# Conditioned residual stack: LoRA, masked skill layer, MoE, expert MLP

A Trainium2 kernel in raw Bass, and a series of changes to it. Each change is traced through the code, then its result is given.

The kernel folds the LoRA layer and the masked skill layer of each batch into one matrix `m`, applies it to the transposed tokens, then runs four groups of gated MLP units: for each batch a shared expert and two chosen experts, then for each batch one chosen expert with biases. Each fp32 operand of the token and MLP products is split into a high and a low F32R part, and each of these products is taken as three matmuls. The sync queue loads weights into two raw slots, the scalar engine makes the high parts, GpSimd and the vector engine make the low parts, and the tensor engine accumulates in eight PSUM banks. `banks[0:4]` hold token transposes and accumulators, `banks[4]` and `banks[5]` hold gate and up results, and `tp_ps` holds the skill sum of batch 1, products and transposes. All ordering between engines is by explicit semaphores whose counts are computed from unit and step numbers.

## The inputs

The reference program's inputs, by name, type and shape:

~~~text
x: float32 [2, 1024, 256]
cond_8: float32 [2, 8]
L0_cond_W_base: float32 [256, 256]
L0_cond_b_base: float32 [256]
L0_cond_As: float32 [8, 16, 256]
L0_cond_Bs: float32 [8, 256, 16]
L1_cond_weight: float32 [8, 256, 256]
L1_cond_mask: float32 [256, 256]
L1_cond_bias: float32 [256]
L2_cond_skill_gate: float32 [8, 256, 1024]
L2_cond_skill_up: float32 [8, 256, 1024]
L2_cond_skill_down: float32 [8, 1024, 256]
L2_cond_shared_gate: float32 [256, 1024]
L2_cond_shared_up: float32 [256, 1024]
L2_cond_shared_down: float32 [1024, 256]
L3_cond_W_up: float32 [8, 512, 256]
L3_cond_b_up: float32 [8, 512]
L3_cond_W_gate: float32 [8, 512, 256]
L3_cond_b_gate: float32 [8, 512]
L3_cond_W_down: float32 [8, 256, 512]
L3_cond_b_down: float32 [8, 256]
~~~

## The kernel

This version passes the check below.

~~~python
from contextlib import ExitStack
import concourse.bass as bass
from concourse import mybir
F32 = mybir.dt.float32
F32R = mybir.dt.float32r
U32 = mybir.dt.uint32
ALU = mybir.AluOpType
ACT = mybir.ActivationFunctionType
P = 128
MOVE = 512
LORA_SCALING = 32.0 / 16.0
MOE_SCALE = 1.0 / 12.0
def cond_residual_stack(nc, x, cond, w_base, b_base, lora_a, lora_b, l1_w, l1_mask, l1_bias,
                        moe_gate, moe_up, moe_down, sh_gate, sh_up, sh_down,
                        w_up, b_up, w_gate, b_gate, w_down, b_down, out):
    B, T, D = x.shape
    G = cond.shape[1]
    R = lora_a.shape[1]
    KD = D // P
    TB = T // P
    CH = T // MOVE
    TC = MOVE // P
    UPQ = 4
    QW = UPQ * P
    QPP = moe_gate.shape[2] // QW
    UPP = QPP * UPQ
    PASSES = 3
    L3U = w_up.shape[1] // P
    G2U = PASSES * UPP
    UNIT0 = [0, G2U, 2 * G2U, 2 * G2U + L3U, 2 * G2U + 2 * L3U]
    END = [CH * u for u in UNIT0[1:]]
    assert (KD, CH, B, L3U, QPP, G * R) == (2, 2, 2, UPQ, 2, P)
    SLOT = 3 * 16
    x_t = x.rearrange("b (t p) d -> p b t d", p=P)
    out_t = out.rearrange("b (t p) d -> p b t d", p=P)
    with ExitStack() as ctx:
        def sb(name, shape, dt=F32):
            return ctx.enter_context(nc.sbuf_tensor(name, shape, dt))
        def sem(name):
            return ctx.enter_context(nc.semaphore(name))
        x_f = sb("x_f", [P, KD, B * T])
        x_hi = sb("x_hi", [P, KD, B * T], F32R)
        x_lo = sb("x_lo", [P, KD, B * T], F32R)
        x_nat = sb("x_nat", [P, B, TB, D])
        g_f = sb("g_f", [P, 2, MOVE])
        h_f = sb("h_f", [P, 2, MOVE])
        h_hi = sb("h_hi", [P, 2, MOVE], F32R)
        h_lo = sb("h_lo", [P, 2, MOVE], F32R)
        raw_gu = sb("raw_gu", [P, QPP, 2, KD, QW])
        raw_dn = sb("raw_dn", [P, QPP, UPQ, D])
        gu_hi = sb("gu_hi", [P, 2, 2 * KD, P], F32R)
        gu_lo = sb("gu_lo", [P, 2, 2 * KD, P], F32R)
        dn_hi = sb("dn_hi", [P, 2, D], F32R)
        dn_lo = sb("dn_lo", [P, 2, D], F32R)
        l3_w = sb("l3_w", [P, B, L3U, 2 * KD * P + D])
        l1_nat = sb("l1_nat", [P, G, KD, D])
        diag = sb("diag", [P, G, P])
        w1_nat = sb("w1_nat", [P, KD, D])
        l3_ug = l1_nat[:, :, :, :].rearrange("p (b a h) k d -> p b a (h k) d", b=B, a=2)
        l3_dn = sb("l3_dn", [P, B, KD, L3U * P])
        ident = sb("ident", [P, P])
        bs_nat = sb("bs_nat", [P, KD, G, R])
        bs_t = sb("bs_t", [P, D])
        as_nat = sb("as_nat", [P, D])
        as_w = sb("as_w", [P, B, D])
        wb = sb("wb", [P, KD, D])
        mask_nat = sb("mask_nat", [P, KD, D])
        mask_t = sb("mask_t", [P, KD, D])
        w0i = sb("w0i", [P, KD, B, D])
        w1it = sb("w1it", [P, KD, B, D])
        m_hi = sb("m_hi", [P, B, KD, D], F32R)
        m_lo = sb("m_lo", [P, B, KD, D], F32R)
        b0_col = sb("b0_col", [P, KD])
        b1_col = sb("b1_col", [P, KD])
        b_eff = sb("b_eff", [P, B, KD])
        cond_r = sb("cond_r", [P, B, G])
        cond_er = sb("cond_er", [P, B])
        lora_s = sb("lora_s", [P, B])
        top_v = sb("top_v", [P, B, 8])
        top_i = sb("top_i", [P, B, 8], U32)
        neg_m = sb("neg_m", [P, B])
        top_e = sb("top_e", [P, B, 8])
        r_sum = sb("r_sum", [P, B])
        r_inv = sb("r_inv", [P, B])
        top_p = sb("top_p", [P, B, 2])
        w_raw = sb("w_raw", [P, B, 2])
        w_part = sb("w_part", [P, B, 2])
        w_pass = sb("w_pass", [P, B, PASSES])
        bu_col = sb("bu_col", [P, B, L3U])
        bg_col = sb("bg_col", [P, B, L3U])
        bd_col = sb("bd_col", [P, B, KD])
        banks = [ctx.enter_context(nc.psum_tensor(f"bank{n}", [P, MOVE], F32)) for n in range(8)]
        acc = banks[0:4]
        act_ps, lin_ps = banks[4], banks[5]
        tp_ps = banks[6:8]
        s_cond, s_er, s_bs, s_as, s_wb, s_mask, s_b0, s_b1 = (
            sem(n) for n in ("cond_in", "er_in", "bs_in", "as_in", "wb_in", "mask_in", "b0_in", "b1_in"))
        s_x = [[sem(f"x_in{b}{c}") for c in range(CH)] for b in range(B)]
        s_l1 = [sem(f"l1_in{n}") for n in range(G // 2)]
        s_raw = [sem(f"raw_in{n}") for n in range(QPP)]
        s_l3 = [sem(f"l3_in{b}") for b in range(B)]
        s_bias = [sem(f"l3_bias_in{b}") for b in range(B)]
        zeroed, ident_ok, diag_ok, wbi_ok, loras_ok, asw_ok = (
            sem(n) for n in ("zeroed", "ident_ok", "diag_ok", "wbi_ok", "loras_ok", "asw_ok"))
        w1n_sum, w1n_masked, w1n_ok, w1t_tp = (sem(n) for n in ("w1n_sum", "w1n_masked", "w1n_ok", "w1t_tp"))
        bst_tp, bst_ok, maskt_tp, maskt_ok = (sem(n) for n in ("bst_tp", "bst_ok", "maskt_tp", "maskt_ok"))
        xt_tp, xt_hi, xt_lo = (sem(n) for n in ("xt_tp", "xt_hi", "xt_lo"))
        w0_mm, w0_ok, w1_mm, w1_masked, w1_ok, w1b_ok, warm = (
            sem(n) for n in ("w0_mm", "w0_ok", "w1_mm", "w1_masked", "w1_ok", "w1b_ok", "warm"))
        m_mm, mhi_ok, mlo_ok, be_mm, be_ok = (sem(n) for n in ("m_mm", "mhi_ok", "mlo_ok", "be_mm", "be_ok"))
        x2_mm, x2_f, x2_hi, x2_lo = (sem(n) for n in ("x2_mm", "x2_f", "x2_hi", "x2_lo"))
        r_max, r_idx, r_neg, r_exp, r_inv_ok, r_p, r_s2, r_w = (
            sem(n) for n in ("r_max", "r_idx", "r_neg", "r_exp", "r_inv_ok", "r_p", "r_s2", "r_w"))
        guhi_ok, gulo_ok, dnhi_ok, dnlo_ok = (sem(n) for n in ("guhi_ok", "gulo_ok", "dnhi_ok", "dnlo_ok"))
        act_mm, lin_mm, g_ok, h_ok, hhi_ok, hlo_ok, down_mm = (
            sem(n) for n in ("act_mm", "lin_mm", "g_ok", "h_ok", "hhi_ok", "hlo_ok", "down_mm"))
        acc_out = sem("acc_out")
        x3_hi, x3_lo = sem("x3_hi"), sem("x3_lo")
        l3_tp, l3_ok = sem("l3_tp"), sem("l3_ok")
        out_tp = [sem(f"out_tp{n}") for n in range(2)]
        out_ok = [sem(f"out_ok{n}") for n in range(2)]
        stored = sem("stored")
        block = ctx.enter_context(nc.Block())
        def tokens(b, c):
            return slice(b * T + c * MOVE, b * T + (c + 1) * MOVE)
        def xt_bank(b, c, k):
            return banks[2 * k + c] if b == 0 else tp_ps[k]
        x2_bank = xt_bank
        def m_bank(b):
            return banks[5] if b == 0 else tp_ps[0]
        def be_bank(b):
            return banks[4] if b == 0 else tp_ps[1]
        def l2_unit(j):
            return j // UPQ, j % UPQ
        @block.sync
        def _(sp):
            sp.dma_start(cond_r[:, :, :], bass.AP(cond.tensor, 0, [[0, P], [G, B], [1, G]])).then_inc(s_cond, 16)
            def load_l1(n):
                sp.dma_start(l1_nat[:, 2 * n:2 * n + 2, :, :].rearrange("p g k d -> p (g k) d"),
                             l1_w[2 * n:2 * n + 2, :, :].rearrange("g (k p) d -> p (g k) d", p=P)
                             ).then_inc(s_l1[n], 16)
            def load_x(b, c):
                sp.dma_start(x_nat[:, b, c * TC:(c + 1) * TC, :], x_t[:, b, c * TC:(c + 1) * TC, :]
                             ).then_inc(s_x[b][c], 16)
            load_l1(0)
            for k in range(KD):
                sp.dma_start(bs_nat[:, k, :, :], lora_b[:, k * P:(k + 1) * P, :].rearrange("e p r -> p e r")
                             ).then_inc(s_bs, 16)
            load_l1(1)
            with nc.allow_non_contiguous_dma(reason="columns"):
                for b in range(B):
                    sp.dma_start(cond_er[:, b:b + 1], bass.AP(cond.tensor, b * G, [[1, G], [0, R], [1, 1]])
                                 ).then_inc(s_er, 16)
            sp.dma_start(as_nat[:, :], lora_a.rearrange("e r c -> (e r) c")).then_inc(s_as, 16)
            load_l1(2)
            load_l1(3)
            sp.dma_start(mask_nat[:, :, :], l1_mask.rearrange("(k p) d -> p k d", p=P)).then_inc(s_mask, 16)
            sp.dma_start(wb[:, :, :], w_base.rearrange("(k p) d -> p k d", p=P)).then_inc(s_wb, 16)
            load_x(0, 0)
            load_x(0, 1)
            with nc.allow_non_contiguous_dma(reason="columns"):
                sp.dma_start(b0_col[:, :], b_base.rearrange("(k p) -> p k", p=P)).then_inc(s_b0, 16)
                sp.dma_start(b1_col[:, :], l1_bias.rearrange("(k p) -> p k", p=P)).then_inc(s_b1, 16)
            def load_quad(slot, gate, up, down):
                cols = slice(slot * QW, (slot + 1) * QW)
                for a, w in ((0, gate), (1, up)):
                    sp.dma_start(raw_gu[:, slot, a, :, :],
                                 w[:, cols].rearrange("(k p) c -> p k c", p=P)).then_inc(s_raw[slot], 16)
                sp.dma_start(raw_dn[:, slot, :, :],
                             down[cols, :].rearrange("(j p) d -> p j d", p=P)).then_inc(s_raw[slot], 16)
            for slot in range(QPP):
                load_quad(slot, sh_gate, sh_up, sh_down)
            for c in range(CH):
                load_x(1, c)
            def load_l3(b):
                e = sp.value_load(top_i[0:1, b, 0:1], min_val=0, max_val=G - 1)
                for a, w in ((0, w_up), (1, w_gate)):
                    sp.dma_start(l3_ug[:, b, a, :, :],
                                 w[bass.ds(e, 1), :, :].rearrange("o (j p) d -> p (o j) d", p=P)
                                 ).then_inc(s_l3[b], 16)
                sp.dma_start(l3_dn[:, b, :, :],
                             w_down[bass.ds(e, 1), :, :].rearrange("o (m p) h -> p (o m) h", p=P)
                             ).then_inc(s_l3[b], 16)
                with nc.allow_non_contiguous_dma(reason="bias columns"):
                    for col, v in ((bu_col, b_up), (bg_col, b_gate), (bd_col, b_down)):
                        sp.dma_start(col[:, b, :], v[bass.ds(e, 1), :].rearrange("o (j p) -> p (o j)", p=P)
                                     ).then_inc(s_bias[b], 16)
            sp.wait_ge(r_idx, B)
            sp.wait_ge(w1n_sum, G)
            sp.wait_ge(w1_mm, KD)
            for b in range(B):
                load_l3(b)
            def freed(q):
                sp.wait_ge(gulo_ok, (q - QPP + 1) * UPQ)
                sp.wait_ge(dnlo_ok, (q - QPP + 1) * UPQ)
            for b in range(B):
                if b:
                    for slot in range(QPP):
                        freed(b * PASSES * QPP + slot)
                        load_quad(slot, sh_gate, sh_up, sh_down)
                with sp.Fori(0, PASSES - 1) as k:
                    e = sp.value_load(top_i[0:1, b, bass.ds(k, 1)], min_val=0, max_val=G - 1)
                    for slot in range(QPP):
                        freed(k * QPP + (b * PASSES + 1) * QPP + slot)
                        cols = slice(slot * QW, (slot + 1) * QW)
                        for a, w in ((0, moe_gate), (1, moe_up)):
                            sp.dma_start(raw_gu[:, slot, a, :, :],
                                         w[bass.ds(e, 1), :, cols].rearrange("o (k p) c -> p (o k) c", p=P)
                                         ).then_inc(s_raw[slot], 16)
                        sp.dma_start(raw_dn[:, slot, :, :],
                                     moe_down[bass.ds(e, 1), cols, :].rearrange("o (j p) d -> p (o j) d", p=P)
                                     ).then_inc(s_raw[slot], 16)
            for b in range(B):
                for c in range(CH):
                    for n in range(2):
                        sp.wait_ge(out_ok[n], b * CH + c + 1)
                        t0 = c * TC + 2 * n
                        sp.dma_start(out_t[:, b, t0:t0 + 2, :], x_nat[:, b, t0:t0 + 2, :]).then_inc(stored, 16)
            sp.wait_ge(stored, 16 * B * CH * 2)
        @block.gpsimd
        def _(pool):
            nc.gpsimd.memset(ident[:, :], 0.0).then_inc(zeroed, 1)
            pool.wait_ge(zeroed, 1)
            nc.gpsimd.affine_select(out=ident[:, :], in_=ident[:, :], compare_op=ALU.not_equal, fill=1.0,
                                    base=0, pattern=[[-1, P]], channel_multiplier=1).then_inc(ident_ok, 1)
            def split_lo(v, slot, gu_src, dn_src):
                pool.wait_ge(guhi_ok, v + 1)
                nc.gpsimd.tensor_tensor(gu_lo[:, slot, :, :], gu_src, gu_hi[:, slot, :, :].bitcast(F32),
                                        ALU.subtract).then_inc(gulo_ok, 1)
                pool.wait_ge(dnhi_ok, v + 1)
                nc.gpsimd.tensor_tensor(dn_lo[:, slot, :], dn_src, dn_hi[:, slot, :].bitcast(F32),
                                        ALU.subtract).then_inc(dnlo_ok, 1)
            def x3_low(b):
                for c in range(CH):
                    for m in range(KD):
                        pool.wait_ge(x3_hi, (b * CH + c) * KD + m + 1)
                        nc.gpsimd.tensor_tensor(x_lo[:, m, tokens(b, c)], x_f[:, m, tokens(b, c)],
                                                x_hi[:, m, tokens(b, c)].bitcast(F32),
                                                ALU.subtract).then_inc(x3_lo, 1)
            def l2_passes(first, last):
                with pool.Fori(first, last) as p:
                    for q in range(QPP):
                        for j in range(UPQ):
                            split_lo(p * UPP + q * UPQ + j, j % 2,
                                     raw_gu[:, q, :, :, j * P:(j + 1) * P].rearrange("p a k c -> p (a k) c"),
                                     raw_dn[:, q, j, :])
            l2_passes(0, PASSES + 1)
            x3_low(0)
            l2_passes(PASSES + 1, 2 * PASSES)
            for b in range(B):
                for j in range(L3U):
                    split_lo(UNIT0[2 + b] + j, j % 2,
                             l3_w[:, b, j, 0:2 * KD * P].rearrange("p (a c) -> p a c", c=P),
                             l3_w[:, b, j, 2 * KD * P:])
                    if b == 0 and j == 2:
                        x3_low(1)
        @block.scalar
        def _(act):
            act.wait_ge(ident_ok, 1)
            act.wait_ge(s_cond, 16)
            for g in range(G):
                nc.scalar.activation(diag[:, g, :], ident[:, :], ACT.Copy, scale=cond_r[:, 1, g:g + 1]
                                     ).then_inc(diag_ok, 1)
            for b in range(B):
                act.wait_ge(r_neg, b + 1)
                nc.scalar.activation(top_e[:, b, :], top_v[:, b, :], ACT.Exp, bias=neg_m[:, b:b + 1],
                                     accum_out=r_sum[:, b:b + 1]).then_inc(r_exp, 1)
            nc.scalar.activation(g_f[:, 0, 0:8], top_v[:, 0, :], ACT.Gelu_apprx_tanh).then_inc(warm, 1)
            act.wait_ge(s_er, 32)
            nc.scalar.activation(lora_s[:, :], cond_er[:, :], ACT.Copy, scale=LORA_SCALING).then_inc(loras_ok, 1)
            act.wait_ge(loras_ok, 1)
            act.wait_ge(s_as, 16)
            for b in range(B):
                nc.scalar.activation(as_w[:, b, :], as_nat[:, :], ACT.Copy, scale=lora_s[:, b:b + 1]
                                     ).then_inc(asw_ok, 1)
            act.wait_ge(bst_tp, 1)
            nc.scalar.activation(bs_t[:, :], banks[5][:, 0:D], ACT.Copy).then_inc(bst_ok, 1)
            act.wait_ge(maskt_tp, 1)
            nc.scalar.activation(mask_t[:, :, :].rearrange("p k d -> p (k d)"), banks[4][:, :], ACT.Copy
                                 ).then_inc(maskt_ok, 1)
            def xt_high(b, c):
                for k in range(KD):
                    act.wait_ge(xt_tp, (b * CH + c) * KD + k + 1)
                    nc.scalar.activation(x_hi[:, k, tokens(b, c)], xt_bank(b, c, k)[:, :], ACT.Copy
                                         ).then_inc(xt_hi, 1)
            def m_high(b):
                act.wait_ge(m_mm, b + 1)
                nc.scalar.activation(m_hi[:, b, :, :], m_bank(b)[:, :].rearrange("p (k d) -> p k d", k=KD),
                                     ACT.Copy).then_inc(mhi_ok, 1)
            def x2_high(b, c):
                for m in range(KD):
                    act.wait_ge(x2_f, (b * CH + c) * KD + m + 1)
                    nc.scalar.activation(x_hi[:, m, tokens(b, c)], x_f[:, m, tokens(b, c)], ACT.Copy
                                         ).then_inc(x2_hi, 1)
            xt_high(0, 0)
            act.wait_ge(w1t_tp, 1)
            nc.scalar.activation(w1it[:, :, 0, :], banks[4][:, :].rearrange("p (k d) -> p k d", k=KD), ACT.Copy
                                 ).then_inc(w1_ok, 1)
            xt_high(0, 1)
            def split_gu(v, slot, src, loaded, count):
                act.wait_ge(loaded, count)
                if not isinstance(v, int) or v >= 2:
                    act.wait_ge(lin_mm, CH * v - CH)
                nc.scalar.activation(gu_hi[:, slot, :, :], src, ACT.Copy).then_inc(guhi_ok, 1)
            def split_dn(v, slot, src, loaded, count):
                act.wait_ge(loaded, count)
                if not isinstance(v, int) or v >= 2:
                    act.wait_ge(down_mm, CH * v - CH)
                nc.scalar.activation(dn_hi[:, slot, :], src, ACT.Copy).then_inc(dnhi_ok, 1)
            def l2_gu(p, j):
                q, u = l2_unit(j)
                split_gu(p * UPP + j, j % 2, raw_gu[:, q, :, :, u * P:(u + 1) * P].rearrange("p a k c -> p (a k) c"),
                         s_raw[q], p * SLOT + SLOT)
            def l2_dn(p, j):
                q, u = l2_unit(j)
                split_dn(p * UPP + j, j % 2, raw_dn[:, q, u, :], s_raw[q], p * SLOT + SLOT)
            def l3_gu(b, j):
                split_gu(UNIT0[2 + b] + j, j % 2,
                         l3_w[:, b, j, 0:2 * KD * P].rearrange("p (a c) -> p a c", c=P),
                         l3_ok, 2 * (b * L3U + j) + 2)
            def l3_dn(b, j):
                split_dn(UNIT0[2 + b] + j, j % 2, l3_w[:, b, j, 2 * KD * P:], l3_ok, 2 * (b * L3U + j) + 2)
            m_high(0)
            l2_gu(0, 0)
            l2_dn(0, 0)
            x2_high(0, 0)
            l2_gu(0, 1)
            x2_high(0, 1)
            start = [lambda: m_high(1), lambda: xt_high(1, 0), lambda: xt_high(1, 1),
                     lambda: x2_high(1, 0), lambda: x2_high(1, 1)]
            def step(s, c, func, bias):
                act.wait_ge(act_mm, s + 1)
                nc.scalar.activation(g_f[:, c, :], act_ps[:, :], func, bias=bias).then_inc(g_ok, 1)
                act.wait_ge(h_ok, s + 1)
                if not isinstance(s, int) or s >= 2:
                    act.wait_ge(down_mm, s - 1)
                nc.scalar.activation(h_hi[:, c, :], h_f[:, c, :], ACT.Copy).then_inc(hhi_ok, 1)
            def l3_evac(b, j):
                half = 3 * P
                for n in range(2):
                    act.wait_ge(l3_tp, 2 * (b * L3U + j) + n + 1)
                    nc.scalar.activation(l3_w[:, b, j, n * half:(n + 1) * half], tp_ps[n][:, 0:half], ACT.Copy
                                         ).then_inc(l3_ok, 1)
            def x3_high(b, c):
                for m in range(KD):
                    act.wait_ge(acc_out, (b * CH + c) * KD + m + 1)
                    nc.scalar.activation(x_hi[:, m, tokens(b, c)], x_f[:, m, tokens(b, c)], ACT.Copy
                                         ).then_inc(x3_hi, 1)
            def l2_pass(p, begins=None, last=False, between=()):
                for j in range(UPP):
                    for c in range(CH):
                        step(p * UPP * CH + j * CH + c, c, ACT.Gelu_apprx_tanh, 0.0)
                        s = j * CH + c
                        if s < len(between):
                            between[s]()
                        if begins is not None and s < L3U:
                            l3_evac(begins, s)
                            if 1 <= s <= CH:
                                x3_high(begins, s - 1)
                        if c == 0:
                            if j + 1 < UPP:
                                l2_dn(p, j + 1)
                            elif last:
                                l3_dn(0, 0)
                            else:
                                l2_dn(p + 1, 0)
                        elif j + 2 < UPP:
                            l2_gu(p, j + 2)
                        elif last:
                            l3_gu(0, j + 2 - UPP)
                        else:
                            l2_gu(p + 1, j + 2 - UPP)
            l2_pass(0, between=start)
            with act.Fori(1, PASSES) as p:
                l2_pass(p)
            l2_pass(PASSES, begins=0)
            for p in range(PASSES + 1, 2 * PASSES):
                l2_pass(p, last=p == 2 * PASSES - 1)
            def out_copy(b, c, n=0):
                act.wait_ge(out_tp[n], b * CH + c + 1)
                t0 = c * TC + 2 * n
                nc.scalar.activation(x_nat[:, b, t0:t0 + 2, :].rearrange("p t d -> p (t d)"),
                                     tp_ps[n][:, :], ACT.Copy).then_inc(out_ok[n], 1)
            for b in range(B):
                act.wait_ge(s_bias[b], 48)
                for j in range(L3U):
                    for c in range(CH):
                        s = j * CH + c
                        step(CH * UNIT0[2 + b] + s, c, ACT.Silu, bu_col[:, b, j:j + 1])
                        if b == 0 and s < L3U:
                            l3_evac(1, s)
                            if 1 <= s <= CH:
                                x3_high(1, s - 1)
                        if b == 1 and 1 <= s <= CH:
                            out_copy(0, s - 1)
                        nb, nj = (b, j + 1 + c) if j + 1 + c < L3U else (b + 1, j + 1 + c - L3U)
                        if nb < B:
                            (l3_gu if c else l3_dn)(nb, nj)
            out_copy(1, 0)
            out_copy(1, 0, n=1)
            out_copy(1, 1)
        @block.tensor
        def _(pe):
            pe.wait_ge(ident_ok, 1)
            def w1_sum(g):
                pe.wait_ge(s_l1[g // 2], 16)
                pe.wait_ge(diag_ok, g + 1)
                for k in range(KD):
                    for o in range(KD):
                        mm = nc.tensor.matmul(tp_ps[k][:, o * P:(o + 1) * P], l1_nat[:, g, o, k * P:(k + 1) * P],
                                              diag[:, g, :], start=(g == 0 and o == 0), stop=(g == G - 1),
                                              skip_group_check=True)
                    if g == G - 1:
                        mm.then_inc(w1_mm, 1)
            for g in range(4):
                w1_sum(g)
            pe.wait_ge(s_bs, 32)
            for k in range(KD):
                mm = nc.tensor.transpose(banks[5][:, k * P:(k + 1) * P],
                                         bs_nat[:, k, :, :].rearrange("p e r -> p (e r)"), ident[:, :])
            mm.then_inc(bst_tp, 1)
            for g in range(4, 6):
                w1_sum(g)
            pe.wait_ge(s_mask, 16)
            for k in range(KD):
                for o in range(KD):
                    mm = nc.tensor.transpose(banks[4][:, k * D + o * P:k * D + (o + 1) * P],
                                             mask_nat[:, o, k * P:(k + 1) * P], ident[:, :])
            mm.then_inc(maskt_tp, 1)
            pe.wait_ge(bst_ok, 1)
            pe.wait_ge(asw_ok, B)
            for k in range(KD):
                nc.tensor.matmul(banks[2 * k + 1][:, :], bs_t[:, k * P:(k + 1) * P],
                                 as_w[:, :, :].rearrange("p b c -> p (b c)"), start=True, stop=True
                                 ).then_inc(w0_mm, 1)
            def xt(b, c):
                pe.wait_ge(s_x[b][c], 16)
                for k in range(KD):
                    for t in range(TC):
                        mm = nc.tensor.transpose(xt_bank(b, c, k)[:, t * P:(t + 1) * P],
                                                 x_nat[:, b, c * TC + t, k * P:(k + 1) * P], ident[:, :])
                    mm.then_inc(xt_tp, 1)
            def m_product(b):
                for cb in range(KD):
                    for k in range(KD):
                        mm = nc.tensor.matmul(m_bank(b)[:, cb * D:(cb + 1) * D],
                                              w0i[:, k, b, cb * P:(cb + 1) * P], w1it[:, k, b, :],
                                              start=(k == 0), stop=(k == KD - 1), skip_group_check=True)
                mm.then_inc(m_mm, 1)
                for m in range(KD):
                    for k in range(KD):
                        mm = nc.tensor.matmul(be_bank(b)[:, m:m + 1],
                                              w1it[:, k, b, m * P:(m + 1) * P], b0_col[:, k:k + 1],
                                              start=(k == 0), stop=(k == KD - 1), skip_group_check=True)
                mm.then_inc(be_mm, 1)
            def x2(b, c):
                pe.wait_ge(xt_lo, (b * CH + c + 1) * KD)
                pe.wait_ge(mhi_ok, b + 1)
                for m in range(KD):
                    n = 0
                    for w, y in ((m_hi, x_hi), (m_lo, x_hi), (m_hi, x_lo)):
                        if m == 0 and w is m_lo:
                            pe.wait_ge(mlo_ok, b + 1)
                        for k in range(KD):
                            mm = nc.tensor.matmul(x2_bank(b, c, m)[:, :], w[:, b, k, m * P:(m + 1) * P],
                                                  y[:, k, tokens(b, c)], start=(n == 0),
                                                  stop=(n == 3 * KD - 1))
                            n += 1
                    mm.then_inc(x2_mm, 1)
            xt(0, 0)
            pe.wait_ge(w1n_ok, KD)
            pe.wait_ge(maskt_ok, 1)
            for k in range(KD):
                for o in range(KD):
                    mm = nc.tensor.transpose(banks[4][:, k * D + o * P:k * D + (o + 1) * P],
                                             w1_nat[:, o, k * P:(k + 1) * P], ident[:, :])
            mm.then_inc(w1t_tp, 1)
            pe.wait_ge(w0_ok, KD * B)
            xt(0, 1)
            pe.wait_ge(s_b0, 16)
            pe.wait_ge(w1_ok, 1)
            m_product(0)
            for g in range(6, G):
                w1_sum(g)
            for c in range(CH):
                x2(0, c)
            def start_before(i):
                if i == 0:
                    pe.wait_ge(w1b_ok, KD)
                    m_product(1)
                elif i <= CH:
                    pe.wait_ge(mlo_ok, B)
                    pe.wait_ge(be_ok, B)
                    pe.wait_ge(xt_lo, (CH + i - 1) * KD)
                    xt(1, i - 1)
                else:
                    pe.wait_ge(xt_lo, 2 * CH * KD)
                    x2(1, 0)
            def start_after(i):
                if i == CH + 1:
                    pe.wait_ge(x2_f, (CH + 1) * KD)
                    x2(1, 1)
            def gate_up(s, slot, b, c, weights_lo=None, tokens_lo=None):
                for a, bank, free, made in ((0, act_ps, g_ok, act_mm), (1, lin_ps, h_ok, lin_mm)):
                    if not isinstance(s, int) or s >= 1:
                        pe.wait_ge(free, s)
                    n = 0
                    for w, y in ((gu_hi, x_hi), (gu_lo, x_hi), (gu_hi, x_lo)):
                        if a == 0 and w is gu_lo and weights_lo is not None:
                            pe.wait_ge(gulo_ok, weights_lo)
                        if a == 0 and y is x_lo and tokens_lo is not None:
                            pe.wait_ge(*tokens_lo)
                        for k in range(KD):
                            mm = nc.tensor.matmul(bank[:, :], w[:, slot, a * KD + k, :], y[:, k, tokens(b, c)],
                                                  start=(n == 0), stop=(n == 3 * KD - 1))
                            n += 1
                    mm.then_inc(made, 1)
            def down(s, u, slot, c, start, stop):
                pe.wait_ge(dnlo_ok, u + 1)
                pe.wait_ge(hhi_ok, s + 1)
                for m in range(KD):
                    for w in (dn_lo, dn_hi):
                        nc.tensor.matmul(acc[2 * m + c][:, :], w[:, slot, m * P:(m + 1) * P], h_hi[:, c, :],
                                         start=start and w is dn_lo, stop=False, skip_group_check=True)
                pe.wait_ge(hlo_ok, s + 1)
                for m in range(KD):
                    mm = nc.tensor.matmul(acc[2 * m + c][:, :], dn_hi[:, slot, m * P:(m + 1) * P], h_lo[:, c, :],
                                          start=False, stop=stop, skip_group_check=True)
                mm.then_inc(down_mm, 1)
            def two_units(u, b, group=None, last=False, hook=None, before=None):
                for i in range(2 * CH):
                    s = u * CH + i
                    weights_lo = tokens_lo = None
                    if i % CH == 0:
                        pe.wait_ge(guhi_ok, u + i // CH + 1)
                        weights_lo = u + i // CH + 1
                    if group is not None and i < CH:
                        hi_ok, lo_ok = (x2_hi, x2_lo) if group < B else (x3_hi, x3_lo)
                        pe.wait_ge(hi_ok, KD * (CH * b + i + 1))
                        tokens_lo = lo_ok, KD * (CH * b + i + 1)
                    gate_up(s, i // CH, b, i % CH, weights_lo, tokens_lo)
                    if before:
                        before(i)
                    if not (group == 0 and i == 0):
                        if group is not None and group > 0 and 1 <= i <= CH:
                            pe.wait_ge(acc_out, KD * (CH * (group - 1) + i))
                        if group == 0 and i == 1:
                            pe.wait_ge(x2_f, KD * CH)
                        down_slot = ((i - 1) // CH) % 2
                        down(s - 1, u + (i - 1) // CH, down_slot, (i - 1) % CH,
                             group is not None and 1 <= i <= CH,
                             (group is not None and group > 0 and i == 0) or (last and i == 2 * CH - 1))
                    if hook:
                        hook(i)
            def l3_transposes(b, j):
                if j == 0:
                    pe.wait_ge(s_l3[b], 48)
                blocks = [l3_ug[:, b, a, j, k * P:(k + 1) * P] for a in range(2) for k in range(KD)]
                blocks += [l3_dn[:, b, m, j * P:(j + 1) * P] for m in range(KD)]
                for n in range(2):
                    if b or j:
                        pe.wait_ge(l3_ok, 2 * (b * L3U + j) + n - 1)
                    for i in range(3):
                        mm = nc.tensor.transpose(tp_ps[n][:, i * P:(i + 1) * P], blocks[3 * n + i], ident[:, :])
                    mm.then_inc(l3_tp, 1)
            def out_transposes(b, c):
                pe.wait_ge(acc_out, KD * (CH * (B + b) + c + 1))
                for n in range(2):
                    if b * CH + c:
                        pe.wait_ge(out_ok[n], b * CH + c)
                    else:
                        pe.wait_ge(l3_ok, 2 * B * L3U)
                    for i in range(2):
                        t0 = b * T + (c * TC + 2 * n + i) * P
                        for m in range(KD):
                            mm = nc.tensor.transpose(tp_ps[n][:, i * D + m * P:i * D + (m + 1) * P],
                                                     x_f[:, m, t0:t0 + P], ident[:, :])
                    mm.then_inc(out_tp[n], 1)
            for b in range(B):
                u0 = UNIT0[b]
                two_units(u0, b, group=b, before=None if b else start_before,
                          hook=(lambda i: l3_transposes(0, i)) if b else start_after)
                with pe.Fori(u0 + 2, u0 + G2U, 2) as u:
                    two_units(u, b)
            for b in range(B):
                u0 = UNIT0[B + b]
                two_units(u0, b, group=B + b,
                          hook=(lambda i: l3_transposes(1, i)) if b == 0 else
                          (lambda i: out_transposes(0, i - 1) if 1 <= i <= CH else None))
                two_units(u0 + 2, b, last=True)
            down(END[3] - 1, UNIT0[4] - 1, 1, CH - 1, False, True)
            out_transposes(1, 0)
            out_transposes(1, 1)
        @block.vector
        def _(dve):
            dve.wait_ge(s_cond, 16)
            for b in range(B):
                nc.vector.max(top_v[:, b, :], cond_r[:, b, :]).then_inc(r_max, 1)
            for b in range(B):
                dve.wait_ge(r_max, b + 1)
                nc.vector.max_index(top_i[:, b, :], top_v[:, b, :], cond_r[:, b, :]).then_inc(r_idx, 1)
                nc.vector.tensor_scalar(neg_m[:, b:b + 1], top_v[:, b, 0:1], -1.0, None, ALU.mult).then_inc(r_neg, 1)
            for g in range(G):
                dve.wait_ge(s_l1[g // 2], 16)
                if g == 0:
                    nc.vector.tensor_scalar(w1_nat[:, :, :], l1_nat[:, 0, :, :], cond_r[:, 0, 0:1], None, ALU.mult
                                            ).then_inc(w1n_sum, 1)
                else:
                    dve.wait_ge(w1n_sum, g)
                    nc.vector.scalar_tensor_tensor(out=w1_nat[:, :, :], in0=l1_nat[:, g, :, :],
                                                   scalar=cond_r[:, 0, g:g + 1], in1=w1_nat[:, :, :],
                                                   op0=ALU.mult, op1=ALU.add).then_inc(w1n_sum, 1)
            dve.wait_ge(s_mask, 16)
            dve.wait_ge(w1n_sum, G)
            nc.vector.tensor_tensor(w1_nat[:, :, :], w1_nat[:, :, :], mask_nat[:, :, :], ALU.mult
                                    ).then_inc(w1n_masked, 1)
            dve.wait_ge(s_wb, 16)
            dve.wait_ge(ident_ok, 1)
            for k in range(KD):
                nc.vector.tensor_tensor(wb[:, k, k * P:(k + 1) * P], wb[:, k, k * P:(k + 1) * P], ident[:, :],
                                        ALU.add).then_inc(wbi_ok, 1)
            dve.wait_ge(w1n_masked, 1)
            for k in range(KD):
                nc.vector.tensor_tensor(w1_nat[:, k, k * P:(k + 1) * P], w1_nat[:, k, k * P:(k + 1) * P],
                                        ident[:, :], ALU.add).then_inc(w1n_ok, 1)
            dve.wait_ge(wbi_ok, KD)
            for k in range(KD):
                dve.wait_ge(w0_mm, k + 1)
                for b in range(B):
                    nc.vector.tensor_tensor(w0i[:, k, b, :], banks[2 * k + 1][:, b * D:(b + 1) * D], wb[:, k, :],
                                            ALU.add).then_inc(w0_ok, 1)
            dve.wait_ge(r_exp, B)
            nc.vector.reciprocal(r_inv[:, :], r_sum[:, :]).then_inc(r_inv_ok, 1)
            dve.wait_ge(r_inv_ok, 1)
            for b in range(B):
                nc.vector.tensor_scalar(top_p[:, b, :], top_e[:, b, 0:2], r_inv[:, b:b + 1], None, ALU.mult
                                        ).then_inc(r_p, 1)
            dve.wait_ge(r_p, B)
            nc.vector.tensor_tensor(r_sum[:, :], top_p[:, :, 0], top_p[:, :, 1], ALU.add).then_inc(r_s2, 1)
            dve.wait_ge(r_s2, 1)
            nc.vector.reciprocal(r_inv[:, :], r_sum[:, :]).then_inc(r_inv_ok, 1)
            dve.wait_ge(r_inv_ok, 2)
            nc.vector.memset(w_pass[:, :, 0:1], 1.0).then_inc(r_w, 1)
            for b in range(B):
                nc.vector.tensor_scalar(w_raw[:, b, :], top_p[:, b, :], r_inv[:, b:b + 1], None, ALU.mult
                                        ).then_inc(r_w, 1)
            dve.wait_ge(r_w, 1 + B)
            nc.vector.tensor_scalar(w_part[:, :, :], w_raw[:, :, :], 1.0 - MOE_SCALE, None, ALU.mult).then_inc(r_w, 1)
            dve.wait_ge(r_w, 2 + B)
            nc.vector.scalar_tensor_tensor(out=w_pass[:, :, 1:PASSES], in0=w_raw[:, :, :], scalar=MOE_SCALE,
                                           in1=w_part[:, :, :], op0=ALU.mult, op1=ALU.add).then_inc(r_w, 1)
            def xt_low(b, c):
                for k in range(KD):
                    dve.wait_ge(xt_hi, (b * CH + c) * KD + k + 1)
                    nc.vector.tensor_tensor(x_lo[:, k, tokens(b, c)], xt_bank(b, c, k)[:, :],
                                            x_hi[:, k, tokens(b, c)].bitcast(F32), ALU.subtract).then_inc(xt_lo, 1)
            def m_low(b):
                dve.wait_ge(mhi_ok, b + 1)
                nc.vector.tensor_tensor(m_lo[:, b, :, :].rearrange("p k d -> p (k d)"), m_bank(b)[:, :],
                                        m_hi[:, b, :, :].rearrange("p k d -> p (k d)").bitcast(F32),
                                        ALU.subtract).then_inc(mlo_ok, 1)
                dve.wait_ge(be_mm, b + 1)
                dve.wait_ge(s_b1, 16)
                nc.vector.tensor_tensor(b_eff[:, b, :], be_bank(b)[:, 0:KD], b1_col[:, :], ALU.add).then_inc(be_ok, 1)
            def x2_low(b, c):
                dve.wait_ge(x2_mm, (b * CH + c + 1) * KD)
                dve.wait_ge(be_ok, b + 1)
                for m in range(KD):
                    nc.vector.tensor_scalar(x_f[:, m, tokens(b, c)], x2_bank(b, c, m)[:, :],
                                            b_eff[:, b, m:m + 1], None, ALU.add).then_inc(x2_f, 1)
                for m in range(KD):
                    dve.wait_ge(x2_hi, (b * CH + c) * KD + m + 1)
                    nc.vector.tensor_tensor(x_lo[:, m, tokens(b, c)], x_f[:, m, tokens(b, c)],
                                            x_hi[:, m, tokens(b, c)].bitcast(F32), ALU.subtract).then_inc(x2_lo, 1)
            xt_low(0, 0)
            xt_low(0, 1)
            m_low(0)
            dve.wait_ge(maskt_ok, 1)
            for k in range(KD):
                dve.wait_ge(w1_mm, k + 1)
                nc.vector.tensor_tensor(w1it[:, k, 1, :], tp_ps[k][:, 0:D], mask_t[:, k, :], ALU.mult
                                        ).then_inc(w1_masked, 1)
            for k in range(KD):
                dve.wait_ge(w1_masked, k + 1)
                nc.vector.tensor_tensor(w1it[:, k, 1, k * P:(k + 1) * P], w1it[:, k, 1, k * P:(k + 1) * P],
                                        ident[:, :], ALU.add).then_inc(w1b_ok, 1)
            x2_low(0, 0)
            x2_low(0, 1)
            def step(s, c, layer, w, between=None):
                dve.wait_ge(lin_mm, s + 1)
                dve.wait_ge(g_ok, s + 1)
                if layer == 2:
                    nc.vector.scalar_tensor_tensor(out=h_f[:, c, :], in0=g_f[:, c, :], scalar=w, in1=lin_ps[:, :],
                                                   op0=ALU.mult, op1=ALU.mult).then_inc(h_ok, 1)
                else:
                    nc.vector.scalar_tensor_tensor(out=h_f[:, c, :], in0=lin_ps[:, :], scalar=w, in1=g_f[:, c, :],
                                                   op0=ALU.add, op1=ALU.mult).then_inc(h_ok, 1)
                if between:
                    between()
                dve.wait_ge(hhi_ok, s + 1)
                nc.vector.tensor_tensor(h_lo[:, c, :], h_f[:, c, :], h_hi[:, c, :].bitcast(F32), ALU.subtract
                                        ).then_inc(hlo_ok, 1)
            def take(group, b, c, blocks=range(KD)):
                dve.wait_ge(down_mm, END[group] - 1 + c)
                for m in blocks:
                    if group < B:
                        nc.vector.tensor_tensor(x_f[:, m, tokens(b, c)], acc[2 * m + c][:, :],
                                                x_f[:, m, tokens(b, c)], ALU.add).then_inc(acc_out, 1)
                    else:
                        nc.vector.scalar_tensor_tensor(out=x_f[:, m, tokens(b, c)], in0=acc[2 * m + c][:, :],
                                                       scalar=bd_col[:, b, m:m + 1], in1=x_f[:, m, tokens(b, c)],
                                                       op0=ALU.add, op1=ALU.add).then_inc(acc_out, 1)
            def out_copy(b, c):
                dve.wait_ge(out_tp[1], b * CH + c + 1)
                nc.vector.tensor_copy(x_nat[:, b, c * TC + 2:c * TC + 4, :].rearrange("p t d -> p (t d)"),
                                      tp_ps[1][:, :]).then_inc(out_ok[1], 1)
            def l2_units(b, p, first):
                with dve.Fori(first, UPP) as j:
                    for c in range(CH):
                        step((b * PASSES + p) * UPP * CH + j * CH + c, c, 2, w_pass[:, b, bass.ds(p, 1)])
            dve.wait_ge(r_w, 3 + B)
            start = [lambda: m_low(1), lambda: xt_low(1, 0), lambda: xt_low(1, 1),
                     lambda: x2_low(1, 0), lambda: x2_low(1, 1)]
            for s in range(3 * CH):
                step(s, s % CH, 2, w_pass[:, 0, 0:1])
                if s < len(start):
                    start[s]()
            l2_units(0, 0, 3)
            with dve.Fori(1, PASSES) as p:
                l2_units(0, p, 0)
            for c in range(CH):
                take(0, 0, c)
                step(END[0] + c, c, 2, w_pass[:, 1, 0:1])
            l2_units(1, 0, 1)
            with dve.Fori(1, PASSES) as p:
                l2_units(1, p, 0)
            for b in range(B):
                dve.wait_ge(s_bias[b], 48)
                for j in range(L3U):
                    for c in range(CH):
                        if j == 0:
                            take(1 + b, 1 - b, c)
                        s = CH * UNIT0[2 + b] + j * CH + c
                        step(s, c, 3, bg_col[:, b, j:j + 1],
                             (lambda: take(3, 1, 0, [0])) if s == END[3] - 1 else None)
                        if b == 1 and 1 <= j * CH + c <= CH:
                            out_copy(0, j * CH + c - 1)
            take(3, 1, 0, [1])
            take(3, 1, 1)
            out_copy(1, 1)
_INS = ['x', 'cond_8', 'L0_cond_W_base', 'L0_cond_b_base', 'L0_cond_As', 'L0_cond_Bs', 'L1_cond_weight',
        'L1_cond_mask', 'L1_cond_bias', 'L2_cond_skill_gate', 'L2_cond_skill_up', 'L2_cond_skill_down',
        'L2_cond_shared_gate', 'L2_cond_shared_up', 'L2_cond_shared_down', 'L3_cond_W_up', 'L3_cond_b_up',
        'L3_cond_W_gate', 'L3_cond_b_gate', 'L3_cond_W_down', 'L3_cond_b_down']
def kernel(**inputs):
    import numpy as _np
    import concourse.bacc as _bacc
    from concourse import mybir as _mybir
    from concourse.bass_utils import run_bass_kernel_spmd as _run
    nc = _bacc.Bacc("TRN2", target_bir_lowering=False, num_devices=1)
    arrays, args = {}, []
    for name in _INS:
        a = _np.ascontiguousarray(inputs[name])
        arrays[f"in_{name}_dram"] = a
        args.append(nc.dram_tensor(f"in_{name}_dram", a.shape, _mybir.dt.from_np(a.dtype), kind="ExternalInput").ap())
    x = inputs['x']
    args.append(nc.dram_tensor("out_dram", x.shape, _mybir.dt.from_np(_np.dtype(x.dtype)), kind="ExternalOutput").ap())
    cond_residual_stack(nc, *args)
    r = _run(nc, [arrays], core_ids=[0])
    return r.results[0]["out_dram"]
~~~

## The check

Each version is built for the chip and then run in the instruction-level simulator with its race detector on. The run must end, and the outputs must be finite and agree with the reference within bounds. A version can fail by a data race (a PSUM bank conflict among them), a semaphore race, a deadlock, NaN or inf, wrong values, a read of memory that it has not written, or a refusal by the build. The simulator fills memory that was never written with NaN and refuses most reads of bytes that still belong to an earlier tile.

## Change 1, to the kernel above

~~~diff
--- before.py
+++ after.py
@@ -433,6 +433,8 @@
                 nc.tensor.matmul(banks[2 * k + 1][:, :], bs_t[:, k * P:(k + 1) * P],
                                  as_w[:, :, :].rearrange("p b c -> p (b c)"), start=True, stop=True
                                  ).then_inc(w0_mm, 1)
+            for g in range(4, G):
+                w1_sum(g)
             def xt(b, c):
                 pe.wait_ge(s_x[b][c], 16)
                 for k in range(KD):
@@ -480,8 +482,6 @@
             pe.wait_ge(s_b0, 16)
             pe.wait_ge(w1_ok, 1)
             m_product(0)
-            for g in range(6, G):
-                w1_sum(g)
             for c in range(CH):
                 x2(0, c)
             def start_before(i):
~~~

The change adds a `w1_sum` loop over `range(4, G)` after the matmuls that raise `w0_mm`, and removes the loop over `range(6, G)` that followed `m_product(0)`. Two things are to be checked: whether `tp_ps` holds its finished sum untouched from the rise of `w1_mm` until the vector engine reads it, and whether every `g` enters the sum in `tp_ps` exactly once.

`w1_sum(7)` raises `w1_mm` with its last matmul for each `k`, and the vector engine reads `tp_ps[k][:, 0:D]` after `dve.wait_ge(w1_mm, k + 1)`. What the tensor engine now issues in between, `xt(0, c)`, the `w1_nat` transposes, `m_product(0)`, `x2(0, c)` and the first `gate_up`, writes only `banks[0]` to `banks[5]`. The next writer of `tp_ps` is `m_product(1)`, behind `pe.wait_ge(w1b_ok, KD)`, and `w1b_ok` reaches 2 only after both reads. The finished sum stays untouched.

`G` is 8. The calls come from `for g in range(4):`, from `for g in range(4, 6):`, which stays in place, and from `for g in range(4, G):`. That gives 0 to 3, then 4 and 5, then 4 to 7: ten calls for eight terms.

`start=(g == 0 and o == 0)` is true only for `g` 0, so the later calls add to what stands in PSUM, and terms 4 and 5 are counted twice. `w1it[:, k, 1, :]` takes that sum, and `m_product(1)` carries it into every token of batch 1. Every wait is met, so the run ends with wrong values there; batch 0 uses `w1_nat` and is unaffected.

Verdict: it gives wrong values.

Result: the version gave wrong values.

~~~text
output 0 (2, 1024, 256): relative error 2.419e-01 (under 2e-2 is asked for); farthest at (1, 919, 255): 5.652328014373779 for 2.620258331298828
~~~

## Change 2, to the kernel above

~~~diff
--- before.py
+++ after.py
@@ -10,6 +10,7 @@
 MOVE = 512
 LORA_SCALING = 32.0 / 16.0
 MOE_SCALE = 1.0 / 12.0
+WARM = 16
 def cond_residual_stack(nc, x, cond, w_base, b_base, lora_a, lora_b, l1_w, l1_mask, l1_bias,
                         moe_gate, moe_up, moe_down, sh_gate, sh_up, sh_down,
                         w_up, b_up, w_gate, b_gate, w_down, b_down, out):
@@ -186,7 +187,7 @@
                         sp.dma_start(col[:, b, :], v[bass.ds(e, 1), :].rearrange("o (j p) -> p (o j)", p=P)
                                      ).then_inc(s_bias[b], 16)
             sp.wait_ge(r_idx, B)
-            sp.wait_ge(w1n_sum, G)
+            sp.wait_ge(w1n_sum, G * KD)
             sp.wait_ge(w1_mm, KD)
             for b in range(B):
                 load_l3(b)
@@ -412,6 +413,8 @@
                                               skip_group_check=True)
                     if g == G - 1:
                         mm.then_inc(w1_mm, 1)
+            for n in range(WARM):
+                nc.tensor.matmul(tp_ps[0][:, 0:P], ident[:, :], ident[:, :], start=True, stop=True)
             for g in range(4):
                 w1_sum(g)
             pe.wait_ge(s_bs, 32)
@@ -419,6 +422,12 @@
                 mm = nc.tensor.transpose(banks[5][:, k * P:(k + 1) * P],
                                          bs_nat[:, k, :, :].rearrange("p e r -> p (e r)"), ident[:, :])
             mm.then_inc(bst_tp, 1)
+            pe.wait_ge(bst_ok, 1)
+            pe.wait_ge(asw_ok, B)
+            for k in range(KD):
+                nc.tensor.matmul(banks[2 * k + 1][:, :], bs_t[:, k * P:(k + 1) * P],
+                                 as_w[:, :, :].rearrange("p b c -> p (b c)"), start=True, stop=True
+                                 ).then_inc(w0_mm, 1)
             for g in range(4, 6):
                 w1_sum(g)
             pe.wait_ge(s_mask, 16)
@@ -427,12 +436,6 @@
                     mm = nc.tensor.transpose(banks[4][:, k * D + o * P:k * D + (o + 1) * P],
                                              mask_nat[:, o, k * P:(k + 1) * P], ident[:, :])
             mm.then_inc(maskt_tp, 1)
-            pe.wait_ge(bst_ok, 1)
-            pe.wait_ge(asw_ok, B)
-            for k in range(KD):
-                nc.tensor.matmul(banks[2 * k + 1][:, :], bs_t[:, k * P:(k + 1) * P],
-                                 as_w[:, :, :].rearrange("p b c -> p (b c)"), start=True, stop=True
-                                 ).then_inc(w0_mm, 1)
             def xt(b, c):
                 pe.wait_ge(s_x[b][c], 16)
                 for k in range(KD):
@@ -602,16 +605,17 @@
                 nc.vector.tensor_scalar(neg_m[:, b:b + 1], top_v[:, b, 0:1], -1.0, None, ALU.mult).then_inc(r_neg, 1)
             for g in range(G):
                 dve.wait_ge(s_l1[g // 2], 16)
-                if g == 0:
-                    nc.vector.tensor_scalar(w1_nat[:, :, :], l1_nat[:, 0, :, :], cond_r[:, 0, 0:1], None, ALU.mult
-                                            ).then_inc(w1n_sum, 1)
-                else:
-                    dve.wait_ge(w1n_sum, g)
-                    nc.vector.scalar_tensor_tensor(out=w1_nat[:, :, :], in0=l1_nat[:, g, :, :],
-                                                   scalar=cond_r[:, 0, g:g + 1], in1=w1_nat[:, :, :],
-                                                   op0=ALU.mult, op1=ALU.add).then_inc(w1n_sum, 1)
+                for k in range(KD):
+                    if g == 0:
+                        nc.vector.tensor_scalar(w1_nat[:, k, :], l1_nat[:, 0, k, :], cond_r[:, 0, 0:1], None,
+                                                ALU.mult).then_inc(w1n_sum, 1)
+                    else:
+                        dve.wait_ge(w1n_sum, (g - 1) * KD + k + 1)
+                        nc.vector.scalar_tensor_tensor(out=w1_nat[:, k, :], in0=l1_nat[:, g, k, :],
+                                                       scalar=cond_r[:, 0, g:g + 1], in1=w1_nat[:, k, :],
+                                                       op0=ALU.mult, op1=ALU.add).then_inc(w1n_sum, 1)
             dve.wait_ge(s_mask, 16)
-            dve.wait_ge(w1n_sum, G)
+            dve.wait_ge(w1n_sum, G * KD)
             nc.vector.tensor_tensor(w1_nat[:, :, :], w1_nat[:, :, :], mask_nat[:, :, :], ALU.mult
                                     ).then_inc(w1n_masked, 1)
             dve.wait_ge(s_wb, 16)
~~~

The change adds `WARM` matmuls into `tp_ps[0]`, issues the `w0_mm` matmuls before `w1_sum(4)`, and computes the `w1_nat` sum in `KD` separate slices. Two things are to be checked: whether every wait on `w1n_sum` names the count at which its slices are complete, and whether the first `w1_sum` matmul into `tp_ps[0]` discards what the `WARM` matmuls left.

With `G` 8 and `KD` 2 the vector engine issues 16 increments, and slice `k` of `g` is number `2g + k + 1`. Instruction `(g, k)` awaits `(g - 1) * KD + k + 1`, the number of the same slice one `g` earlier. The vector queue is strict FIFO, so the single increment that may still be missing belongs to the other slice. Both remaining waits ask for `G * KD`, 16: one precedes the mask multiply over all of `w1_nat`, the other precedes `load_l3`, which overwrites `l1_nat` through `l3_ug`. Each count means all slices are complete.

The 16 `WARM` matmuls write columns 0 to 127 of `tp_ps[0]`. `w1_sum(0)` starts with `o` 0 and `start=True` on 128 partitions. By the Trainium skill's PSUM page this clears the bits of the whole bank and overwrites those columns; `o` 1 then overwrites 128 to 255. Matmuls complete in program order, so nothing of the warm-up remains.

The moved matmuls wait on `bst_ok` and `asw_ok`. The scalar engine raises both from `bst_tp`, already issued, and from loads, behind `ident_ok`, which the tensor engine has passed, and `r_neg`, which needs only the load of `cond_r`. `w0_mm` reaches 2.

Verdict: it passes the check.

Result: the version passed the check.

## Change 3, to the kernel above

~~~diff
--- before.py
+++ after.py
@@ -10,6 +10,7 @@
 MOVE = 512
 LORA_SCALING = 32.0 / 16.0
 MOE_SCALE = 1.0 / 12.0
+WARM = 16
 def cond_residual_stack(nc, x, cond, w_base, b_base, lora_a, lora_b, l1_w, l1_mask, l1_bias,
                         moe_gate, moe_up, moe_down, sh_gate, sh_up, sh_down,
                         w_up, b_up, w_gate, b_gate, w_down, b_down, out):
@@ -186,7 +187,7 @@
                         sp.dma_start(col[:, b, :], v[bass.ds(e, 1), :].rearrange("o (j p) -> p (o j)", p=P)
                                      ).then_inc(s_bias[b], 16)
             sp.wait_ge(r_idx, B)
-            sp.wait_ge(w1n_sum, G)
+            sp.wait_ge(w1n_sum, G * KD)
             sp.wait_ge(w1_mm, KD)
             for b in range(B):
                 load_l3(b)
@@ -412,6 +413,8 @@
                                               skip_group_check=True)
                     if g == G - 1:
                         mm.then_inc(w1_mm, 1)
+            for n in range(WARM):
+                nc.tensor.matmul(tp_ps[0][:, 0:P], ident[:, :], ident[:, :], start=True, stop=True)
             for g in range(4):
                 w1_sum(g)
             pe.wait_ge(s_bs, 32)
@@ -419,6 +422,12 @@
                 mm = nc.tensor.transpose(banks[5][:, k * P:(k + 1) * P],
                                          bs_nat[:, k, :, :].rearrange("p e r -> p (e r)"), ident[:, :])
             mm.then_inc(bst_tp, 1)
+            pe.wait_ge(bst_ok, 1)
+            pe.wait_ge(asw_ok, B)
+            for k in range(KD):
+                nc.tensor.matmul(banks[2 * k + 1][:, :], bs_t[:, k * P:(k + 1) * P],
+                                 as_w[:, :, :].rearrange("p b c -> p (b c)"), start=True, stop=True
+                                 ).then_inc(w0_mm, 1)
             for g in range(4, 6):
                 w1_sum(g)
             pe.wait_ge(s_mask, 16)
@@ -427,12 +436,6 @@
                     mm = nc.tensor.transpose(banks[4][:, k * D + o * P:k * D + (o + 1) * P],
                                              mask_nat[:, o, k * P:(k + 1) * P], ident[:, :])
             mm.then_inc(maskt_tp, 1)
-            pe.wait_ge(bst_ok, 1)
-            pe.wait_ge(asw_ok, B)
-            for k in range(KD):
-                nc.tensor.matmul(banks[2 * k + 1][:, :], bs_t[:, k * P:(k + 1) * P],
-                                 as_w[:, :, :].rearrange("p b c -> p (b c)"), start=True, stop=True
-                                 ).then_inc(w0_mm, 1)
             def xt(b, c):
                 pe.wait_ge(s_x[b][c], 16)
                 for k in range(KD):
~~~

The change adds `WARM` matmuls into `tp_ps[0]`, issues the `w0_mm` matmuls before `w1_sum(4)`, and sets the sync queue's wait on `w1n_sum` to `G * KD`. Two things are to be checked: whether the first `w1_sum` matmul into `tp_ps[0]` discards what the `WARM` matmuls left, and whether the vector engine's increments bring `w1n_sum` to `G * KD`.

The 16 `WARM` matmuls write columns 0 to 127 of `tp_ps[0]`. `w1_sum(0)` opens that bank with `start=True` at `o` 0, on all 128 partitions, which clears the bank's bits and overwrites the columns; `o` 1 overwrites the next 128. Matmuls complete in program order, so the warm-up is discarded.

On the vector engine each `g` from 0 to 7 issues one instruction with `.then_inc(w1n_sum, 1)`. That is 8 increments, enough for its own `dve.wait_ge(w1n_sum, G)`. The sync queue asks for `G * KD`, 16, and stands there at 8, with `load_l3` and all reloads of `raw_gu` and `raw_dn` behind it.

`s_raw[0]` therefore stays at 48, three DMAs of 16. In the first `l2_pass` the scalar engine finishes step 13 (`j` 6, `c` 1) and calls `l2_gu(1, 0)`, which waits for 96. `g_ok` stays at 14. The vector engine's step 14 and the tensor engine's `gate_up` for step 15 both wait for `g_ok` 15, and GpSimd waits for `guhi_ok` 9 with 8 given. No queue moves: a deadlock.

Verdict: it deadlocks.

Result: the version deadlocked.

~~~text
DeadlockException: Deadlock detected!
simulate(): machine quiescent with 33 timeline(s) still parked — deadlock:
  core 0 I-1821: parked on DeviceAcquire { device: Engine { engine: PE, component: WAIT_STAGE }, role: OTHER, parts: DeviceParts { mask: 65535, mode: 0 } }
  core 0 I-1821: parked on SemWait { wait: SyncWait { sync_type: semaphore, id: 169, ant_name: Some("g_ok"), wait_mode: sem_ge_reg, wait_value: None, wait_reg: Some("PE_tmp_1818") }, receive_overhead_ns: 29 }
  core 0 I-1822: parked on DeviceAcquire { device: Engine { engine: PE, component: WAIT_STAGE }, role: OTHER, parts: DeviceParts { mask: 65535, mode: 0 } }
  core 0 I-1823: parked on DeviceAcquire { device: Engine { engine: PE, component: WAIT_STAGE }, role: OTHER, parts: DeviceParts { mask: 65535, mode: 0 } }
[cut]
~~~
